# A change to a kernel

A Trainium2 kernel in Tile for eight cores. Each change is traced through the code before it is run; then its result is given, and at the end why.

## The inputs

From the reference program:

~~~python
kernel_name = 'mk_flamingo_gated_d1_seqx_r4_439fe1'
~~~

The reference program's inputs, by name, type and shape, before any split over the cores:

~~~text
x: bfloat16 [8, 256, 512]
ctx_2048: bfloat16 [8, 256, 512]
g_xattn: bfloat16 [1]
g_ffn: bfloat16 [1]
L0_xattn_Wq: bfloat16 [1024, 512]
L0_xattn_Wk: bfloat16 [512, 128]
L0_xattn_Wv: bfloat16 [512, 128]
L0_xattn_Wsk: bfloat16 [512, 128]
L0_xattn_Wsv: bfloat16 [512, 128]
L0_xattn_Wo: bfloat16 [512, 512]
L0_ffn_w_router: bfloat16 [512, 128]
L0_ffn_w_gate: bfloat16 [512, 2048]
L0_ffn_w_up: bfloat16 [512, 2048]
L0_ffn_w_down: bfloat16 [256, 512]
L0_ffn_amplitudes: bfloat16 [128, 8, 2]
L0_ffn_expert_scale: bfloat16 [128]
L0_ffn_shared_w_gate: bfloat16 [512, 512]
L0_ffn_shared_w_up: bfloat16 [512, 512]
L0_ffn_shared_w_down: bfloat16 [512, 512]
~~~

## The kernel

This version passes the check below.

~~~python
import numpy as np
import ml_dtypes
import concourse.bass as bass
import concourse.tile as tile
from concourse import mybir
BF = mybir.dt.bfloat16
F32 = mybir.dt.float32
ALU = mybir.AluOpType
ACTF = mybir.ActivationFunctionType
AX = mybir.AxisListType
P = 128
T = 256
HID = 512
NKV = 8
G = 4
D = 16
BIG = 1e30
QW = 512
KB = (slice(0, 4), slice(2, 8))
KW = (256, 384)
CORES = ("core_a", "core_b", "hbm")
def input_shard_spec():
    return {"x": (CORES, None, None), "ctx_2048": (CORES, None, None)}
def _bf(a):
    return np.asarray(a, np.float32).astype(ml_dtypes.bfloat16)
def _split(a):
    hi = _bf(a).astype(np.float32)
    lo = _bf(np.asarray(a, np.float64) - hi).astype(np.float32)
    return hi, lo
def _tables():
    q = np.arange(T)
    qb, qi = q // 32, q % 32
    slopes = 2.0 ** (-8.0 * np.arange(32) / 32)
    hi, lo = _split(slopes)
    se = hi + lo
    qa = np.zeros((16, NKV, 8, G, 32), np.float32)
    h = np.arange(32).reshape(NKV, 1, G, 1)
    pos = np.arange(T).reshape(1, 8, 1, 32) - 128.0
    qa[0] = np.broadcast_to(hi[h], qa[0].shape)
    qa[1] = np.broadcast_to(lo[h], qa[1].shape)
    sh, sl = _split(-se[h] * pos)
    qa[2], qa[3] = np.broadcast_to(sh, qa[0].shape), np.broadcast_to(sl, qa[0].shape)
    for b in range(8):
        qa[5 + b, :, b] = 1.0
    qm = np.zeros((3, 32, T), np.float32)
    r = np.arange(32)[:, None]
    for c in range(3):
        diag = (qb % 3 == c)[None, :] & (qi[None, :] < r)
        far = ((qb - 2) % 3 == c)[None, :] & (qi[None, :] >= r)
        qm[c] = diag | far
    k = np.arange(T)
    kb = k // 32
    ka = np.zeros((16, T), np.float32)
    ka[0] = ka[1] = k - 128.0
    ka[2] = ka[3] = 1.0
    ka[4] = 1.0
    for b in range(8):
        ka[5 + b] = np.where((b < kb) | (b > kb + 2), -BIG, 0.0)
    km = np.zeros((3, 32, T), np.float32)
    for c in range(3):
        km[c] = np.where((kb % 3 == c)[None, :] & ((k % 32)[None, :] == r), -BIG, 0.0)
    two = lambda a: np.repeat(a.reshape(-1, 8, 1, 32), 2, axis=2)
    rows = []
    for t in range(2):
        q_ = qa.reshape(16, NKV, 2, 4 * G * 32)[:, :, t]
        k_ = np.broadcast_to(two(ka)[:, KB[t]].reshape(16, 1, -1), (16, NKV, KW[t]))
        rows.append(_bf(np.concatenate([q_, k_], axis=2).reshape(16, -1)))
    return (
        *rows,
        _bf(np.concatenate([qm.reshape(96, T), two(km).reshape(96, 2 * T)], axis=1)),
        _bf(np.eye(P)),
    )
def kernel(tc: tile.TileContext, ins: dict, outs: list) -> None:
    nc = tc.nc
    r0_n, r1_n, m_n, id_n = _tables()
    r_d = [nc.inline_tensor(r0_n, name="tab_r0"), nc.inline_tensor(r1_n, name="tab_r1")]
    m_d = nc.inline_tensor(m_n, name="tab_m")
    id_d = nc.inline_tensor(id_n, name="tab_id")
    with (
        tc.sbuf_pool(name="const", bufs=1) as cp,
        tc.sbuf_pool(name="work", bufs=2) as wp,
        tc.psum_pool(name="big", bufs=2) as pb,
        tc.psum_pool(name="mid", bufs=4) as ps,
    ):
        every = cp.tile([P, 8, 2, HID], BF, name="every")
        with (
            tc.collective(replica_groups=[list(range(8))], shared_outs=[every[:]], sems=3) as cc,
            tc.manual_schedule(),
        ):
            _body(tc, ins, outs[0], cc, every, cp, wp, pb, ps, (r_d, m_d, id_d))
def _body(tc, ins, out, cc, every, cp, wp, pb, ps, tabs):
    nc = tc.nc
    r_d, m_d, id_d = tabs
    pc4 = lambda ap: ap.rearrange("(p c) n -> p c n", c=4)
    cp4 = lambda ap: ap.rearrange("(c p) n -> p c n", p=P)
    mhalf = cp.tile([P, 2], F32, name="mhalf")
    warm = cp.tile([P, 512], BF, name="warm")
    wtmp = cp.tile([P, 1], F32, name="wtmp")
    xin = cp.tile([P, 2, HID], BF, name="xin")
    cin = cp.tile([P, 2, HID], BF, name="cin")
    ident = cp.tile([P, P], BF, name="ident")
    wsk = cp.tile([P, 4, P], BF, name="wsk")
    wk = cp.tile([P, 4, P], BF, name="wk")
    wsv = cp.tile([P, 4, P], BF, name="wsv")
    wv = cp.tile([P, 4, P], BF, name="wv")
    wq = cp.tile([P, 8, HID], BF, name="wq")
    m_sb = cp.tile([P, 3 * T], BF, name="m_sb")
    qm_sb, km_sb = m_sb[:, 0:T], m_sb[:, T : 3 * T]
    QK = [cp.tile([P, NKV, QW + KW[t]], BF, name="QK%d" % t) for t in range(2)]
    qk = [cp.tile([P, QW + KW[t]], BF, name="qk%d" % t) for t in range(2)]
    wo = cp.tile([P, 4, HID], BF, name="wo")
    wr = cp.tile([P, 4, P], BF, name="wr")
    wg = cp.tile([P, 4, 2048], BF, name="wg")
    wu = cp.tile([P, 4, 2048], BF, name="wu")
    sg = cp.tile([P, 4, HID], BF, name="sg")
    su = cp.tile([P, 4, HID], BF, name="su")
    sd = cp.tile([P, 4, HID], BF, name="sd")
    wd = cp.tile([P, 2, HID], BF, name="wd")
    gx = cp.tile([P, 1], BF, name="gx")
    gf = cp.tile([P, 1], BF, name="gf")
    amp = cp.tile([P, 8, 2], BF, name="amp")
    esc = cp.tile([P, 1], BF, name="esc")
    PT = [cp.tile([P, NKV, G, w], BF, name="PT%d" % w) for w in (256, 384)]
    PT32 = [a[:].bitcast(F32) for a in PT]
    V = cp.tile([P, 4, NKV, D + 1], BF, name="V")
    rows_x = lambda name, t: ins[name][0, t * P : (t + 1) * P]
    put_r = lambda t: nc.sync.dma_start(out=QK[t][112:128].rearrange("p g n -> p (g n)"), in_=r_d[t][:, :])
    nc.sync.dma_start(out=xin[:, 0], in_=rows_x("x", 0))
    nc.sync.dma_start(out=ident[:], in_=id_d[:, :])
    nc.sync.dma_start(out=cin[:, 0], in_=rows_x("ctx_2048", 0))
    nc.sync.dma_start(out=xin[:, 1], in_=rows_x("x", 1))
    nc.sync.dma_start(out=wq[:, 0:4], in_=pc4(ins["L0_xattn_Wq"][0:HID]))
    nc.sync.dma_start(out=wq[:, 4:8], in_=pc4(ins["L0_xattn_Wq"][HID:]))
    nc.sync.dma_start(out=wsk[:], in_=pc4(ins["L0_xattn_Wsk"][:, :]))
    nc.sync.dma_start(out=wk[:], in_=pc4(ins["L0_xattn_Wk"][:, :]))
    nc.sync.dma_start(out=cin[:, 1], in_=rows_x("ctx_2048", 1))
    put_r(0)
    nc.sync.dma_start(out=wsv[:], in_=pc4(ins["L0_xattn_Wsv"][:, :]))
    nc.sync.dma_start(out=wv[:], in_=pc4(ins["L0_xattn_Wv"][:, :]))
    put_r(1)
    nc.sync.dma_start(out=gx[:], in_=ins["g_xattn"][:].unsqueeze(0).to_broadcast([P, 1]))
    nc.sync.dma_start(out=gf[:], in_=ins["g_ffn"][:].unsqueeze(0).to_broadcast([P, 1]))
    nc.sync.dma_start(out=amp[:], in_=ins["L0_ffn_amplitudes"][:, :, :])
    nc.sync.dma_start(out=esc[:], in_=ins["L0_ffn_expert_scale"][:].unsqueeze(1))
    nc.gpsimd.dma_start(out=m_sb[0:96], in_=m_d[:, :])
    nc.vector.memset(mhalf[:], -0.5)
    nc.vector.memset(warm[:], 0.0)
    nc.vector.memset(PT32[1][:, :, :, 64:96], 0.0)
    nc.vector.memset(PT32[1][:, :, :, 160:192], 0.0)
    nc.gpsimd.memset(V[:, :, :, D : D + 1], 1.0)
    nc.gpsimd.memset(PT32[0][:, :, :, 0:32], 0.0)
    nc.scalar.activation(wtmp[:], mhalf[:, 0:1], ACTF.Exp)
    def warm_pe(n):
        pw0 = ps.tile([P, 512], F32, name="mid")
        for i in range(n):
            nc.tensor.matmul(pw0[:], warm[:, 0:P], warm[:], start=True, stop=True)
    warm_pe(7)
    ffn = [False]
    def small(shape, dtype=F32):
        return pb.tile(shape, dtype, name="big") if ffn[0] else ps.tile(shape, dtype, name="mid")
    def ln_stats(src):
        mv = wp.tile([P, 2], F32, name="mv")
        rs = wp.tile([P, 1], F32, name="rs")
        sts = wp.tile([P, 6], F32, name="st")
        nc.vector.bn_stats(sts[:], src)
        nc.vector.bn_aggr(mv[:], sts[:])
        nc.vector.tensor_scalar(rs[:], mv[:, 1:2], 1e-5, None, ALU.add)
        nc.gpsimd.tensor_tensor(rs[:], rs[:], mhalf[:, 0:1], ALU.pow)
        return mv, rs
    def ln_apply(dst, src, mv, rs):
        nc.vector.tensor_scalar(dst, src, mv[:, 0:1], rs[:], ALU.subtract, ALU.mult)
    def transpose4(dst, src, eng, inter):
        pt = small([P, 4, P], BF)
        v = src.rearrange("q (p c) -> q c p", c=4) if inter else src.rearrange("q (c p) -> q c p", c=4)
        for c in range(4):
            nc.tensor.transpose(pt[:, c], v[:, c], ident[:])
        copy = nc.scalar.copy if eng is nc.scalar else eng.tensor_copy
        src = pt[:] if len(dst.shape) == 3 else pt[:].rearrange("p c (b k) -> p c b k", k=32)
        copy(dst, src)
    actT = cp.tile([P, 8, 2 * T], BF, name="actT")
    for u in range(2):
        nc.gpsimd.memset(
            actT[:, 4 * u : 4 * u + 4].bitcast(F32).rearrange("p c (b s k) -> p c b s k", s=2, k=16)[:, :, :, 1 - u], 0.0
        )
    def act_blocks(c, s, t):
        return actT[:, c].rearrange("p c (b s k) -> p c b s k", s=2, k=32)[:, :, 4 * t : 4 * t + 4, s]
    xn = cp.tile([P, 2, HID], BF, name="xn")
    wqp = cp.tile([P, 8, G, P], BF, name="wqp")
    def permute_wq(c):
        nc.vector.tensor_copy(
            wqp[:, c].rearrange("p j (g d) -> p g j d", d=D),
            wq[:, c].rearrange("p (g j d) -> p g j d", g=NKV, j=G),
        )
    def consts(eng, t, g):
        copy = eng.copy if eng is nc.scalar else eng.tensor_copy
        copy(
            QK[t][0:96, g, 0:QW].rearrange("p (b j i) -> p b j i", j=G, i=32),
            qm_sb[0:96, t * P : (t + 1) * P].rearrange("p (b i) -> p b i", i=32).unsqueeze(2).to_broadcast([96, 4, G, 32]),
        )
        copy(QK[t][0:96, g, QW:], km_sb[0:96, 64 * KB[t].start : 64 * KB[t].stop])
    def put_qk(q, t, g):
        q.dma_start(out=QK[t][96:112, g], in_=qk[t][16 * g : 16 * g + 16])
    pqs = {}
    def proj_q(t, c):
        if c == 0:
            pqs[t] = [pb.tile([P, 2, 512], F32, name="big") for _ in range(2)]
        for j in range(G):
            nc.tensor.matmul(
                pqs[t][j // 2][:, j % 2, 0:P],
                wqp[:, c, j],
                act_blocks(slice(c, c + 1), c // 4, t)[:, 0],
                start=(c == 0),
                stop=(c == 7),
            )
    def evac_q(t):
        for h in range(2):
            dst = qk[t][:, 0:QW].rearrange("p (b j i) -> p j b i", j=G, i=32)[:, 2 * h : 2 * h + 2]
            src = pqs[t][h][:, :, 0:P].rearrange("p j (b i) -> p j b i", i=32)
            if h or t:
                nc.scalar.mul(dst, src, 0.25)
            else:
                nc.vector.tensor_scalar(dst, src, 0.25, None, ALU.mult)
    kps = {}
    def proj_k(s, w, t):
        pk = kps[s, t] = ps.tile([P, P], F32, name="mid")
        for c in range(4):
            nc.tensor.matmul(
                pk[:], w[:, c], act_blocks(slice(4 * s + c, 4 * s + c + 1), s, t)[:, 0], start=(c == 0), stop=(c == 3)
            )
    def evac_k(s, t, u):
        copy = nc.scalar.copy if s == 0 or t == 1 else nc.vector.tensor_copy
        dst = qk[u][:, QW:].rearrange("p (b s k) -> p b s k", s=2, k=32)[:, :, s]
        v = kps[s, t][:].rearrange("p (b k) -> p b k", k=32)
        if u == 0:
            copy(dst, v)
        elif t == 0:
            copy(dst[:, 0:2], v[:, 2:4])
        else:
            copy(dst[:, 2:6], v)
    ctx_c, x_c = slice(0, 4), slice(4, 8)
    lns = [ln_stats(xin[:, t]) for t in range(2)]
    transpose4(act_blocks(ctx_c, 0, 0), cin[:, 0], nc.scalar, True)
    for t in range(2):
        ln_apply(xn[:, t], xin[:, t], *lns[t])
    transpose4(act_blocks(x_c, 1, 0), xn[:, 0], nc.scalar, True)
    for c in range(8):
        permute_wq(c)
        proj_q(0, c)
    proj_k(0, wsk, 0)
    proj_k(1, wk, 0)
    for g in range(4, 8):
        consts(nc.gpsimd, 0, g)
    evac_q(0)
    evac_k(0, 0, 0)
    evac_k(1, 0, 0)
    for g in range(4):
        put_qk(nc.sync, 0, g)
        put_qk(nc.gpsimd, 0, g + 4)
    nc.sync.dma_start(out=wr[:], in_=pc4(ins["L0_ffn_w_router"][:, :]))
    for h in range(2):
        nc.sync.dma_start(out=wo[:, 2 * h : 2 * h + 2], in_=cp4(ins["L0_xattn_Wo"][256 * h : 256 * h + 256]))
    evac_k(0, 0, 1)
    consts(nc.vector, 0, 0)
    transpose4(act_blocks(ctx_c, 0, 1), cin[:, 1], nc.scalar, True)
    evac_k(1, 0, 1)
    proj_k(0, wsk, 1)
    consts(nc.vector, 0, 1)
    transpose4(act_blocks(x_c, 1, 1), xn[:, 1], nc.scalar, True)
    for c in range(4):
        proj_q(1, c)
    for g in range(2, 4):
        consts(nc.vector, 0, g)
    for g in range(6, 8):
        consts(nc.vector, 1, g)
    def proj_v(kb):
        pv = ps.tile([P, P], F32, name="mid")
        for c in range(8):
            nc.tensor.matmul(
                pv[:], actT[:, c, kb * P : (kb + 1) * P], (wsv, wv)[c // 4][:, c % 4], start=(c == 0), stop=(c == 7)
            )
        nc.scalar.copy(V[:, kb, :, 0:D], pv[:].rearrange("p (g d) -> p g d", d=D))
    loads = []
    def load_cols(dst, src, c0):
        for c in (c0, c0 + 256):
            loads.append((dst[:, :, c : c + 256], pc4(src[:, c : c + 256])))
    load_cols(wg, ins["L0_ffn_w_gate"], 0)
    load_cols(wu, ins["L0_ffn_w_up"], 0)
    for n in range(1, 4):
        load_cols(wg, ins["L0_ffn_w_gate"], 512 * n)
        load_cols(wu, ins["L0_ffn_w_up"], 512 * n)
    load_cols(sg, ins["L0_ffn_shared_w_gate"], 0)
    load_cols(su, ins["L0_ffn_shared_w_up"], 0)
    loads.append((wd[:], cp4(ins["L0_ffn_w_down"][:, :])))
    for h in range(2):
        loads.append((sd[:, 2 * h : 2 * h + 2], cp4(ins["L0_ffn_shared_w_down"][256 * h : 256 * h + 256])))
    def load(n=1):
        for _ in range(min(n, len(loads))):
            o, i_ = loads.pop(0)
            nc.gpsimd.dma_start(out=o, in_=i_)
    load(2)
    consts(nc.gpsimd, 1, 0)
    Mx = cp.tile([P, 2, NKV, 4], BF, name="Mx")
    def row_max(t, g, pr):
        w = 128 if t == 0 and pr == 0 else 192
        pt = pb.tile([P, 2, 512], F32, name="big") if t == 0 and 2 <= g < 6 and pr else ps.tile([P, 2, 256], F32, name="mid")
        for i in range(2):
            b = 2 * pr + i
            kb = max(0, 4 * t + b - 2) - KB[t].start
            nc.tensor.matmul(
                pt[:, i, 0:w],
                QK[t][:, g, b * P : (b + 1) * P],
                QK[t][:, g, QW + 64 * kb : QW + 64 * kb + w],
                start=True,
                stop=True,
            )
        nc.vector.tensor_reduce(Mx[:, t, g, 2 * pr : 2 * pr + 2], pt[:, :, 0:w], AX.X, ALU.max, negate=True)
    mTs = [cp.tile([8, P], BF, name="mT%d" % i) for i in range(4)]
    def put_max(t, gp):
        pm = ps.tile([8, P], BF, name="mid")
        nc.tensor.transpose(pm[:], Mx[:, t, 2 * gp : 2 * gp + 2].rearrange("p g b -> p (g b)"), ident[:])
        mT = mTs[gp]
        nc.scalar.copy(mT[:], pm[:])
        for u in range(2):
            nc.sync.dma_start(
                out=QK[t][116:117, 2 * gp + u, 0:QW].rearrange("p (b n) -> p b n", b=4), in_=mT[4 * u : 4 * u + 4]
            )
    def probs(t, g):
        pt = pb.tile([P, 1024], F32, name="big")
        v = pt[:, 512:].rearrange("p (j u n) -> p u j n", j=G, u=2)
        w = pt[:, 0:768].rearrange("p (u j n) -> p u j n", j=G, u=3)
        if t == 0:
            pieces = ((1, 2, 2, w[:, 0]), (0, 0, 2, w[:, 1]), (0, 2, 2, w[:, 2]))
        else:
            pieces = ((2, 0, 4, pt[:, 0:512].rearrange("p (j n) -> p j n", j=G)), (3, 2, 2, v[:, 0]), (1, 0, 2, v[:, 1]))
        for kb, b0, nb, o in pieces:
            nc.tensor.matmul(
                o.rearrange("p j (b i) -> p j b i", i=32),
                QK[t][:, g, QW + P * (kb - t) : QW + P * (kb - t + 1)],
                QK[t][:, g, b0 * P : (b0 + nb) * P].rearrange("p (b j i) -> p j b i", j=G, i=32),
                start=True,
                stop=True,
            )
        if t == 0:
            nc.scalar.activation(PT[0][:, g, :, 64:].rearrange("p j (u n) -> p u j n", u=3), w, ACTF.Exp)
        else:
            nc.scalar.activation(
                PT[1][:, g].rearrange("p j (u n) -> p u j n", u=2)[:, :, :, 0:P],
                pt[:].rearrange("p (u j n) -> p u j n", u=2, j=G),
                ACTF.Exp,
            )
    on = [cp.tile([P, 32, D], BF, name="on%d" % t) for t in range(2)]
    po = {}
    def pv_mm(t, g):
        slots = ((0, 128), (1, 0)) if t == 0 else ((1, 256), (2, 0), (3, 128))
        if g % 2 == 0:
            po[t] = ps.tile([P, 8, 17], F32, name="mid")
        for j in range(G):
            for i, (kb, s0) in enumerate(slots):
                nc.tensor.matmul(
                    po[t][:, (g % 2) * 4 + j],
                    PT[t][:, g, j, s0 : s0 + P],
                    V[:, kb, g],
                    start=(i == 0),
                    stop=(i == len(slots) - 1),
                )
        if g % 2:
            rc = wp.tile([P, 8, 1], F32, name="rc")
            nc.vector.reciprocal(rc[:], po[t][:, :, 16:17])
            u = g // 2
            nc.vector.tensor_tensor(
                on[t][:, 8 * u : 8 * u + 8], po[t][:, :, 0:16], rc[:].to_broadcast([P, 8, 16]), ALU.mult
            )
    tgx = cp.tile([P, 1], F32, name="tgx")
    tgf = cp.tile([P, 1], F32, name="tgf")
    mixs = cp.tile([P, 8], BF, name="mixs")
    x1 = [cp.tile([P, HID], F32, name="x1_%d" % t) for t in range(2)]
    xT = [cp.tile([P, 4, P], BF, name="xT%d" % t) for t in range(2)]
    oT = [actT[:, 4 * t : 4 * t + 4, 0:P] for t in range(2)]
    st = {}
    def post_a(t):
        transpose4(oT[t], on[t][:].rearrange("p h d -> p (h d)"), nc.vector if t == 0 else nc.scalar, False)
    def post_b(t):
        pw = small([P, HID])
        for c in range(4):
            nc.tensor.matmul(pw[:], oT[t][:, c], wo[:, c], start=(c == 0), stop=(c == 3))
        nc.vector.scalar_tensor_tensor(x1[t][:], pw[:], tgx[:], xin[:, t], ALU.mult, ALU.add)
        st[t] = ln_stats(x1[t][:])
    def post_c(t):
        ln_apply(xn[:, t], x1[t][:], *st[t])
    def post_d(t):
        transpose4(xT[t][:], xn[:, t], nc.vector if t == 0 else nc.scalar, True)
    dg = [cp.tile([P, 8, P], BF, name="dg%d" % t) for t in range(2)]
    rt = [{}, {}]
    def router_a(t):
        f = lambda n, w, d=F32: wp.tile([P, w], d, name=n)
        pl = small([P, P])
        for c in range(4):
            nc.tensor.matmul(pl[:], xT[t][:, c], wr[:, c], start=(c == 0), stop=(c == 3))
        r = rt[t]
        r.update(lg=f("lg", P), t8=f("t8", 8), nm=f("nm", 1), ex=f("ex", P), zs=f("zs", 1), e4=f("e4", 4), s4=f("s4", 1))
        nc.vector.tensor_copy(r["lg"][:], pl[:])
        nc.vector.max(r["t8"][:], r["lg"][:])
        nc.vector.tensor_scalar(r["nm"][:], r["t8"][:, 0:1], -1.0, None, ALU.mult)
        nc.scalar.activation(r["ex"][:], r["lg"][:], ACTF.Exp, bias=r["nm"][:], accum_out=r["zs"][:])
        nc.scalar.activation(r["e4"][:], r["t8"][:, 0:4], ACTF.Exp, bias=r["nm"][:], accum_out=r["s4"][:])
    def router_b(t):
        r = rt[t]
        lr = wp.tile([P, P], F32, name="lr")
        cf = wp.tile([P, P], BF, name="cf")
        rd = wp.tile([P, 1], F32, name="rd")
        nc.vector.memset(r["t8"][:, 4:8], 3e38)
        nc.vector.match_replace(lr[:], r["t8"][:], r["lg"][:], -3e38)
        nc.vector.tensor_tensor(lr[:], lr[:], r["lg"][:], ALU.not_equal)
        nc.vector.tensor_tensor(cf[:], lr[:], r["ex"][:], ALU.mult)
        nc.vector.scalar_tensor_tensor(rd[:], r["zs"][:], 1e-8, r["s4"][:], ALU.mult, ALU.add)
        nc.vector.reciprocal(rd[:], rd[:])
        r.update(cf=cf, rd=rd)
    def router_c(t):
        r = rt[t]
        pc = small([P, P], BF)
        nc.tensor.transpose(pc[:], r["cf"][:], ident[:])
        cT = wp.tile([P, P], BF, name="cT")
        nc.scalar.copy(cT[:], pc[:])
        r.update(cT=cT)
    def router_d(t):
        r = rt[t]
        pk8 = small([P, 8])
        nc.tensor.matmul(pk8[:], r["cT"][:], mixs[:], start=True, stop=True)
        c8 = wp.tile([P, 8], F32, name="c8")
        nc.vector.tensor_scalar(c8[:], pk8[:], r["rd"][:], 1.0 if t else 0.5, ALU.mult, ALU.mult)
        for k in range(8):
            eng = nc.gpsimd if k >= (3 if t == 0 else 4) else nc.vector
            eng.tensor_scalar(dg[t][:, k], ident[:], c8[:, k : k + 1], None, ALU.mult)
    def mix_table():
        sq = cp.tile([P, 8, 2], F32, name="sq")
        p8 = cp.tile([P, 8], F32, name="p8")
        p1 = cp.tile([P, 1], F32, name="p1")
        nc.vector.tensor_tensor(sq[:], amp[:], amp[:], ALU.mult)
        nc.vector.tensor_tensor(p8[:], sq[:, :, 0], sq[:, :, 1], ALU.add)
        nc.vector.reduce_sum(p1[:], p8[:], axis=AX.X)
        nc.vector.tensor_scalar(p1[:], p1[:], 1e-8, None, ALU.add)
        nc.vector.reciprocal(p1[:], p1[:])
        nc.vector.tensor_tensor(p1[:], p1[:], esc[:], ALU.mult)
        nc.vector.tensor_scalar(mixs[:], p8[:], p1[:], None, ALU.mult)
    mine = cp.tile([P, 2, HID], BF, name="mine")
    bs = [wq[:, 4 * t : 4 * t + 4].rearrange("p c n -> p (c n)") for t in range(2)]
    sb = [cp.tile([P, 4, P], BF, name="sb%d" % t) for t in range(2)]
    mx = [cp.tile([P, 2, P], BF, name="mx%d" % t) for t in range(2)]
    def block(t, n, between=None):
        s = slice(512 * n, 512 * (n + 1))
        x = xT[t]
        pg = ps.tile([P, 512], F32, name="mid")
        for c in range(4):
            nc.tensor.matmul(pg[:], x[:, c], wg[:, c, s], start=(c == 0), stop=(c == 3))
        if between:
            between()
        sl = wp.tile([P, 512], BF, name="sl")
        if t:
            nc.scalar.activation(sl[:], pg[:], ACTF.Silu)
        else:
            nc.scalar.activation(sl[:], pg[:], ACTF.Tanh, scale=0.5)
            nc.vector.scalar_tensor_tensor(sl[:], sl[:], 1.0, pg[:], ALU.add, ALU.mult)
        pu = ps.tile([P, 512], F32, name="mid")
        for c in range(4):
            nc.tensor.matmul(pu[:], x[:, c], wu[:, c, s], start=(c == 0), stop=(c == 3))
        if t:
            up = pu[:]
        else:
            ub = wp.tile([P, 512], BF, name="up")
            nc.scalar.copy(ub[:], pu[:])
            up = ub[:]
        nc.vector.tensor_tensor(bs[t][:, s], sl[:], up, ALU.mult)
    def shared(t, hf):
        pg = small([P, 2, 256]) if t or hf == 0 else ps.tile([P, 2, 256], F32, name="mid")
        for u, w in ((0, sg), (1, su)):
            for i in range(2):
                ii = 2 * hf + i
                for c in range(4):
                    nc.tensor.matmul(
                        pg[:, u, i * P : (i + 1) * P],
                        w[:, c, ii * P : (ii + 1) * P],
                        xT[t][:, c],
                        start=(c == 0),
                        stop=(c == 3),
                    )
        sl = wp.tile([P, 256], BF, name="sl2")
        dst = sb[t][:, 2 * hf : 2 * hf + 2].rearrange("p i q -> p (i q)")
        if t:
            nc.scalar.activation(sl[:], pg[:, 0], ACTF.Silu)
            nc.vector.tensor_tensor(dst, sl[:], pg[:, 1], ALU.mult)
        else:
            nc.scalar.activation(sl[:], pg[:, 0], ACTF.Tanh, scale=0.5)
            nc.vector.scalar_tensor_tensor(sl[:], sl[:], 1.0, pg[:, 0], ALU.add, ALU.mult)
            nc.vector.scalar_tensor_tensor(dst, sl[:], 0.5, pg[:, 1], ALU.mult, ALU.mult)
    def mix(t):
        pm = small([P, 2, P])
        for ih in range(2):
            for k in range(8):
                nc.tensor.matmul(
                    pm[:, ih],
                    bs[t][:, k * 256 + ih * P : k * 256 + (ih + 1) * P],
                    dg[t][:, k],
                    start=(k == 0),
                    stop=(k == 7),
                )
        (nc.scalar.copy if t else nc.vector.tensor_copy)(mx[t][:], pm[:])
    def down(t, cols):
        w = cols.stop - cols.start
        pd = small([P, w])
        for i in range(4):
            nc.tensor.matmul(pd[:], sb[t][:, i], sd[:, i, cols], start=(i == 0), stop=False)
        for i in range(2):
            nc.tensor.matmul(pd[:], mx[t][:, i], wd[:, i, cols], start=False, stop=(i == 1))
        nc.vector.scalar_tensor_tensor(mine[:, t, cols], pd[:], tgf[:], x1[t][:, cols], ALU.mult, ALU.add)
    def send(sem, t, cols):
        return cc.remote_dma_broadcast_einops(
            every[:, :, t, cols], mine[:, t, cols], remote_sem=cc.sems[sem], repeat="R p f -> S p R f"
        )
    def store(sem, inc, t, cols):
        cc.wait_inc(cc.sems[sem], inc, acquire=[every[:, :, t, cols]])
        nc.sync.dma_start(
            out=out[:, t * P : (t + 1) * P, cols].rearrange("r p f -> p r f"), in_=every[:, :, t, cols]
        )
    ITEMS = [(t, gp) for t in range(2) for gp in range(4)]
    LAG = 3
    for s in range(8 + LAG + 1):
        rm = [(ITEMS[s][0], 2 * ITEMS[s][1] + g, p) for g in range(2) for p in range(2)] if s < 8 else []
        pr = [(ITEMS[s - LAG][0], 2 * ITEMS[s - LAG][1] + g) for g in range(2)] if 0 <= s - LAG < 8 else []
        pv = [(ITEMS[s - LAG - 1][0], 2 * ITEMS[s - LAG - 1][1] + g) for g in range(2)] if s > LAG else []
        if s < 8:
            row_max(*rm[0])
            row_max(*rm[1])
            if s == 0:
                proj_k(1, wk, 1)
                evac_k(0, 1, 1)
                evac_k(1, 1, 1)
            if s == 4:
                proj_v(2)
                proj_v(3)
            for h in range(2):
                if pr:
                    probs(*pr[h])
                if s == 0:
                    proj_q(1, 4 + 2 * h)
                    proj_q(1, 5 + 2 * h)
                if s and pr and h == 0:
                    put_max(*ITEMS[s - 1])
                if s == 1:
                    proj_v(h)
                row_max(*rm[2 + h])
                if s and not pr and h == 0:
                    put_max(*ITEMS[s - 1])
                if s in (1, 2):
                    put_qk(nc.sync, 1, 2 * s - 2 + h)
            for a in pv:
                pv_mm(*a)
        else:
            for h in range(2):
                if pr:
                    probs(*pr[h])
                if s == LAG + 5 and h == 0:
                    put_max(*ITEMS[7])
                    post_a(0)
                    mix_table()
                if s == LAG + 7 and h:
                    post_d(0)
                if s < LAG + 8:
                    pv_mm(*pv[h])
            if s == LAG + 5:
                post_b(0)
                for o, i_ in loads:
                    nc.sync.dma_start(out=o, in_=i_)
        if s == 0:
            evac_q(1)
            for g in range(4, 8):
                put_qk(nc.gpsimd, 1, g)
            for g in range(1, 6):
                consts(nc.gpsimd, 1, g)
                load()
            load(len(loads) - 7)
        if s == LAG + 3:
            nc.scalar.activation(tgx[:], gx[:], ACTF.Tanh)
            nc.scalar.activation(tgf[:], gf[:], ACTF.Tanh)
        if s == LAG + 6:
            post_c(0)
    full = slice(0, HID)
    lo, hi = slice(0, HID // 2), slice(HID // 2, HID)
    router_a(0)
    pv_mm(1, 6)
    pv_mm(1, 7)
    ffn[0] = True
    router_b(0)
    block(0, 0)
    post_a(1)
    block(0, 1)
    router_c(0)
    post_b(1)
    post_c(1)
    block(0, 2)
    router_d(0)
    block(0, 3)
    shared(0, 0)
    post_d(1)
    shared(0, 1)
    router_a(1)
    router_b(1)
    block(1, 0, lambda: mix(0))
    down(0, full)
    inc0 = send(0, 0, full)
    router_c(1)
    block(1, 1)
    router_d(1)
    block(1, 2)
    store(0, inc0, 0, full)
    block(1, 3)
    shared(1, 0)
    shared(1, 1)
    mix(1)
    down(1, lo)
    inc1 = send(1, 1, lo)
    down(1, hi)
    inc2 = send(2, 1, hi)
    store(1, inc1, 1, lo)
    store(2, inc2, 1, hi)
~~~

## The check

Each version is built for the chip and then run in the instruction-level simulator with its race detector on. The run must end, and the outputs must be finite and agree with the reference within bounds. A version can fail by a data race, a semaphore race, a deadlock, NaN or inf, wrong values, a read of memory that it has not written, or a refusal by the build. The simulator fills memory that was never written with NaN and refuses most reads of bytes that still belong to an earlier tile. Tile gives a tile its slot at its first write; tiles of one tag take their slots in the order in which the code first writes them, while other ready work may be reordered; a deadlock over slots is found when the kernel is built.

## Change 1, to the kernel above

~~~diff
--- before.py
+++ after.py
@@ -3,6 +3,11 @@
 import concourse.bass as bass
 import concourse.tile as tile
 from concourse import mybir
+from concourse.libnrt import (
+    PhysicalAddress,
+    get_dma_mask_from_physical,
+    logical_to_physical_core_id,
+)
 BF = mybir.dt.bfloat16
 F32 = mybir.dt.float32
 ALU = mybir.AluOpType
@@ -617,8 +622,25 @@
     shared(1, 1)
     mix(1)
     down(1, lo)
-    inc1 = send(1, 1, lo)
     down(1, hi)
-    inc2 = send(2, 1, hi)
-    store(1, inc1, 1, lo)
-    store(2, inc2, 1, hi)
+    for arm in tc.SwitchCoreId([mybir.EngineType.Pool], n=128):
+        rank = arm.logical % 8
+        phys = [logical_to_physical_core_id(arm.logical - rank + r, arm.node_id_4) for r in range(8)]
+        root = PhysicalAddress.from_phys(phys[0], node_id=arm.node_id_4)
+        masks = [get_dma_mask_from_physical(p, phys[0]) for p in phys]
+        for sem, cols in ((1, lo), (2, hi)):
+            cc.remote_dma(
+                every[:, rank, 1, cols],
+                mine[:, 1, cols],
+                remote_sem=cc.sems[sem],
+                pid=root.pnc,
+                routing_id=root.rid,
+                dma_engine_mask=masks[rank],
+            )
+        if rank == 0:
+            for sem, cols in ((1, lo), (2, hi)):
+                cc.wait_inc(cc.sems[sem], sum(m.bit_count() for m in masks), acquire=[every[:, :, 1, cols]])
+    for cols in (lo, hi):
+        nc.sync.dma_start(
+            out=out[:, P : 2 * P, cols].rearrange("r p f -> p r f"), in_=every[:, :, 1, cols]
+        )
~~~

### Trace

1. Hunks, in order.
   - Imports: three names from `concourse.libnrt`, pure Python at build time. They touch no buffer.
   - Tail, removals: `inc1 = send(1, 1, lo)`, `inc2 = send(2, 1, hi)`, and both `store(1, ...)` and `store(2, ...)`. These were the two broadcasts on sems 1 and 2, their two waits, and the two output DMAs.
   - Tail, additions: a `tc.SwitchCoreId` on Pool with 128 arms. Each arm has two `cc.remote_dma` from `mine[:, 1, cols]` into `every[:, rank, 1, cols]`, addressed to `root`. Two `cc.wait_inc` stand under `if rank == 0`. After the switch, two `nc.sync.dma_start` copy `every[:, :, 1, cols]` to `out[:, P : 2 * P, cols]`.
   - Order: `down(1, hi)` now comes before any send of the second half.

2. Imports and names. `PhysicalAddress`, `get_dma_mask_from_physical` and `logical_to_physical_core_id` are all imported before use. `mybir` is already imported, so `mybir.EngineType.Pool` has its module. The signatures of these helpers are not printed, so nothing is concluded about them beyond the names resolving.

3. The move of `down(1, hi)`. With `ffn[0]` true, `small([P, w])` takes a `[P, 256]` F32 tile of tag `big` from `pb`, bufs=2. The two calls `down(1, lo)` and `down(1, hi)` come in the same order as before, with no allocation added. The DVE `scalar_tensor_tensor` calls write `mine[:, 1, 0:256]` and then `mine[:, 1, 256:512]`. send formerly between them allocates no pool tile, so slot order is unchanged.

4. Source of the sends. Are both halves of `mine[:, 1]` written before the Pool engine sends them? `down` writes `mine[:, t, cols]` with t=1 for lo and hi, both earlier in the code. Tile tracks these reads after writes and places the semaphores. The source AP is `[128, 256]` BF, and partitions come from dim 0. The destination `every[:, rank, 1, cols]` is also `[128, 256]`. The shapes agree.

5. Destination indices, by rank. `rank = arm.logical % 8`.
   - Logical 0: rank 0, phys list over logical 0..7, destination `every[:, 0, 1, cols]` on phys[0].
   - Logical 3: rank 3, `arm.logical - rank + r` gives 0..7 again, destination `every[:, 3, 1, cols]`, still on phys[0].
   - Logical 7: rank 7, slot 7, on phys[0].
   - Logical 127: rank 7, base 120. That arm is for another group of eight.

   The eight senders write eight disjoint slices of the root's `every`, and lo and hi are disjoint columns. No two remote writes overlap. The important fact is the recipient: `pid=root.pnc, routing_id=root.rid` names one core. The removed `send` used `repeat="R p f -> S p R f"`, which produced a copy on each of the eight cores.

6. The semaphores. On the root, sem 1 takes increments from eight lo sends and sem 2 from eight hi sends. The wait is `sum(m.bit_count() for m in masks)`, one count per selected DMA engine per sender. Can an incomplete set of increments meet it? Every sender contributes `masks[rank].bit_count()`, so the sum is reached only when all eight have finished every engine. This agrees with the Trainium skill's DMA page on completion counts: each participating engine's last descriptor is a strongly ordered increment after its data, and only the full count means the data has landed. Sem 0 is used only by the t=0 broadcast, so no other increment meets these waits. Whether `remote_dma` increments exactly once per mask bit is not printed; the count is consistent with that reading.

7. Is a wait left without an incrementer? On ranks 1..7 no wait on sem 1 or 2 exists, and none of their sems is incremented. On rank 0 both waits follow its own two sends in the same arm, so Pool does not stand in front of its own contribution. The seven others do not wait for rank 0 on sems 1 and 2. No cycle forms.

8. The root's store. `acquire=[every[:, :, 1, cols]]` sits in the arm on Pool; the store is after the switch on the SP queue. Tile sees the acquire as an access to those bytes and the store as a later read, so the SP DMA waits on Pool. On rank 0 both column halves hold all eight ranks' data before the store.

9. The store on ranks 1..7. The loop `for cols in (lo, hi)` is outside both the `if rank == 0` and the switch, so every core runs it. Who writes `every[:, :, 1, :]` on, say, rank 3?
   - Its own `remote_dma` writes slot 3 of the root's memory, not its own.
   - The seven other cores also write the root.
   - `send(0, 0, full)` is a broadcast with t=0, filling only `every[:, :, 0, :]`.
   - No `memset` touches `every`; it is allocated once in `cp` with `every = cp.tile([P, 8, 2, HID], BF, name="every")`.
   - The removed `send(1, 1, lo)` and `send(2, 1, hi)` were the only writers of index 1 on these cores.

   So on ranks 1..7 all 8 × 512 elements per partition at index 1 are unwritten when SP reads them. Even rank 3's own result in `mine[:, 1]` is never put in its local `every`.

10. What that read does. `every` owns its bytes alone in a bufs=1 pool, so no earlier tile's data lies there and the refusal for foreign bytes does not apply. Unwritten bytes hold the simulator's NaN fill. The two DMAs carry it into `out[:, 128:256, :]` for all eight r on seven of the eight cores. Nothing after them overwrites those rows; `store(0, inc0, 0, full)` writes only rows 0..127.

11. Could this be harmless because only the root's output counts? The passing code broadcasts each half to all cores and every core stores the whole `out`, with no rank condition. Nothing printed limits the comparison to core 0; the check asks that the outputs be finite. That selection is unseen, so it leaves some chance of a pass.

12. Weighing. Slots, send shapes, counts on the root and ordering of the root's store raise no fault. The certain fault, on every schedule, is that seven cores store an `every[:, :, 1]` that nobody wrote. Its class lies between an unwritten read and NaN. Since unwritten SBUF is filled with NaN rather than refused, the expected sign is NaN in rows 128..255 of the output on the non-root cores.

Verdict before the run: it produces NaN or inf (chance of passing: 10 in 100).

### Result

The version read memory that it had not written, or went out of bounds.

~~~text
concourse.bass_interp.WorkerFailure: Worker process crashed during simulation: 2 (exit code 1), 3 (exit code 1), 4 (exit code 1), 5 (exit code 1), 6 (exit code 1), 7 (exit code 1), 8 (exit code 1)
Worker 2 raised RuntimeError: Attempt to read data for sbuf tensor every_106 (id: 6) accessed memory that's uninitialized
(The other workers' errors are in this exception's `raised`, and on stderr.)
~~~

## Why change 1 failed

Another version passed the same check. Against the failing version:

~~~diff
--- before.py
+++ after.py
@@ -623,7 +623,7 @@
     mix(1)
     down(1, lo)
     down(1, hi)
-    for arm in tc.SwitchCoreId([mybir.EngineType.Pool], n=128):
+    for arm in tc.SwitchCoreId([mybir.EngineType.Pool, mybir.EngineType.SP], n=128):
         rank = arm.logical % 8
         phys = [logical_to_physical_core_id(arm.logical - rank + r, arm.node_id_4) for r in range(8)]
         root = PhysicalAddress.from_phys(phys[0], node_id=arm.node_id_4)
@@ -640,7 +640,6 @@
         if rank == 0:
             for sem, cols in ((1, lo), (2, hi)):
                 cc.wait_inc(cc.sems[sem], sum(m.bit_count() for m in masks), acquire=[every[:, :, 1, cols]])
-    for cols in (lo, hi):
-        nc.sync.dma_start(
-            out=out[:, P : 2 * P, cols].rearrange("r p f -> p r f"), in_=every[:, :, 1, cols]
-        )
+                nc.sync.dma_start(
+                    out=out[:, P : 2 * P, cols].rearrange("r p f -> p r f"), in_=every[:, :, 1, cols]
+                )
~~~

The cause is in the code. Each core's `cc.remote_dma` writes `every[:, rank, 1, cols]` with `pid=root.pnc`, so all 16 slices (8 ranks, two halves) land on the core of rank 0. The loop `for cols in (lo, hi)` stands after the switch and outside `if rank == 0`, so every core reads its own `every[:, :, 1, cols]`. On the other seven cores nothing fills index 1: `send(0, 0, full)` fills index 0, and the broadcasts that filled index 1 there are gone.

Those cores are not held either. By the settled rule, `cc.wait_inc` only declares a count, and a dependent after the join waits for the largest count over the arms, to which the join pads the others. The store therefore runs and reads unwritten SBUF. The message names `every_106` as uninitialized on worker 2 and lists seven crashed workers, 2 to 8. That worker 1 is the root is likely.

The repair moves the store under `if rank == 0` and adds `mybir.EngineType.SP`, since the store is issued from `nc.sync`. That cures the read: only the core that receives the data reads it. In the original kernel the broadcasts to all cores protected the same read.

On a chip (not run) the seven stores would copy leftover bytes into rows 128 to 255 of `out`. Whether anything uses those copies, or shares them with the root, is not printed.

The trace in hindsight. The cause was reached, in step 9, but the predicted form of the failure was wrong.

Steps 10 and 12 are false in "The two DMAs carry it into `out`" and "filled with NaN rather than refused". The message refuses the read itself, so no NaN travels.

Step 8 is false in "the SP DMA waits on Pool": `wait_inc` executes nothing, and the store waits for the declared count. Step 7's "Pool does not stand in front of its own contribution" is true but rests on the same misreading; the declaration holds no engine. Step 7 is false in "On ranks 1..7 no wait on sem 1 or 2 exists, and none of their sems is incremented": the store after the join waits for the largest count on those cores too, and the join's padding meets that wait without any data.

Step 6's one increment per mask bit rested on unprinted lines. Step 11's doubt is settled: the read fails before any comparison, and the passing version has only rank 0 store these rows.

To carry over. When a broadcast to all cores becomes a send to one root, check that every read of the gathered buffer is restricted to that root; a wait declared only in the root's arm does not keep the other cores from reading after the join.
